# A change to a kernel

A Trainium2 kernel in raw Bass. Each change is traced through the code before it is run; then its result is given, and at the end why.

## The inputs

From the reference program:

~~~python
kernel_name = 'mk_dlrm_tower_d1_rec_r8_67cc8b'
~~~

The reference program's inputs, by name, type and shape:

~~~text
r_dense_x: float32 [2048, 128]
ids: int32 [2048, 26]
tbl_0: float32 [12500, 128]
tbl_1: float32 [1250, 128]
tbl_2: float32 [1000, 128]
tbl_3: float32 [125000, 128]
tbl_4: float32 [12500, 128]
tbl_5: float32 [1000, 128]
tbl_6: float32 [12500, 128]
tbl_7: float32 [1250, 128]
tbl_8: float32 [1000, 128]
tbl_9: float32 [1250, 128]
tbl_10: float32 [1000, 128]
tbl_11: float32 [12500, 128]
tbl_12: float32 [12500, 128]
tbl_13: float32 [1250, 128]
tbl_14: float32 [1250, 128]
tbl_15: float32 [12500, 128]
tbl_16: float32 [12500, 128]
tbl_17: float32 [1250, 128]
tbl_18: float32 [1250, 128]
tbl_19: float32 [1250, 128]
tbl_20: float32 [1250, 128]
tbl_21: float32 [1250, 128]
tbl_22: float32 [1250, 128]
tbl_23: float32 [1000, 128]
tbl_24: float32 [1250, 128]
tbl_25: float32 [1250, 128]
W_top1: float32 [479, 512]
b_top1: float32 [512]
W_top2: float32 [512, 256]
b_top2: float32 [256]
W_top3: float32 [256, 1]
~~~

## The kernel

This version passes the check below.

~~~python
from contextlib import ExitStack
import concourse.bass as bass
from concourse import mybir
F32 = mybir.dt.float32
F32R = mybir.dt.float32r
I32 = mybir.dt.int32
ALU = mybir.AluOpType
ACT = mybir.ActivationFunctionType
P = 128
NF = 26
NV = NF + 1
D = 128
B = 2048
TILES = 4
CS = TILES * P
CHUNKS = B // CS
HALF = TILES // 2
HS = HALF * P
QUAD = 32
Q = P // QUAD
GROUPS = P // Q
ROUND = 8
ROUNDS = GROUPS // ROUND
GG = NF // 2
PAIRS = NV * (NV - 1) // 2
G_OF = [(0, 5), (5, 11), (11, 26)]
KZ = len(G_OF)
K1 = KZ + 1
H1, H2 = 512, 256
N1, N2 = H1 // P, H2 // P
TURN = 4
LOOKED = {2: 8, 5: 8, 8: 8, 10: 8, 23: 8, 1: 10}
LF = list(LOOKED)
NL = len(LF)
LP = 125
PART = {f: LOOKED[f] // 2 for f in LF}
PARTS = max(PART.values())
TURNS = [(0, 3, 6, 9), (12, 15, 18, 21), (13, 16, 19, 22), (11, 14, 17, 20), (4, 7, 24, 25)]
ROWS = [f for t in TURNS for f in t]
NG = len(ROWS)
BATCHES = len(TURNS)
K_OF = [120, 111, 120, D]
LAST_POOL = range(0, NF, 3)
LAST_SP = [g for g in range(NF) if g not in LAST_POOL]
IDS = 3
PAIRS_STEP = 4
L20 = N1
L30 = L20 + N2
USES = L30 + 1
SPLITS = K1 + N1
L_FIRST = 8
STEPS = [
    "T0 L0 T1 L1 T2 L2 T3 L3 T4 L4 S3 L5 G0 L6 G1 L7 G2 G3".split(),
    "T0 L0 T1 L1 T2 L2 T3 L3 T4 S0 G0 S1 S2 E0 G1 E1 E2 G2 E3 E4 E5 G3 E6".split(),
]
LAST_STEPS = [
    "T0 T1 T2 T3 T4 S3 G0 G1 G2 G3".split(),
    "S0 S1 S2 E0 E1 E2 E3 E4 E5 E6 T0 T1 T2 T3 T4 G0 G1 G2 G3".split(),
]
FIRST_STEPS = "L0 L1 L2 L3 L4 L5 L6 L7 T0 L8 T1 L9 T2 L10 T3 L11 T4".split()
assert 2 * NL % IDS == 0 and len(FIRST_STEPS) == 2 * NL + BATCHES
assert N2 == 2 and NV <= QUAD and D == P and LP * max(LOOKED.values()) == 1250
assert sorted(ROWS + LF) == list(range(NF)) and TILES == 4 and USES == 7 and 2 * PARTS == 10
def pair_start(g):
    return g * NV - g * (g + 1) // 2
def k_rows(t):
    g0, g1 = G_OF[t]
    return pair_start(g0), pair_start(g1)
def runs(batch):
    out, at = [], 0
    while at < len(batch):
        n = 1
        while at + n < len(batch) and (n == 1 or batch[at + n] - batch[at + n - 1] == batch[at + 1] - batch[at]):
            n += 1
        out.append((at, batch[at], batch[at + 1] - batch[at] if n > 1 else 1, n))
        at += n
    return out
def in_first(c):
    return isinstance(c, int) and c == 0
def in_last(c):
    return isinstance(c, int) and c == CHUNKS - 1
def lookup_halves(c, k):
    if in_last(c) and k >= HALF:
        return []
    start = k // HALF * 2 * NL + (L_FIRST if k % HALF else 0)
    return [divmod(start + j, 2) for j in range(2 * NL - L_FIRST if k % HALF else L_FIRST)]
def tile_steps(c, k):
    halves = lookup_halves(c, k)
    for name in (LAST_STEPS if in_last(c) and k >= HALF else STEPS)[k % HALF]:
        kind, n = name[0], int(name[1:])
        if kind == "L":
            if halves:
                yield kind, *halves[n]
        elif in_first(c) and (kind in "SE" and k < HALF or kind == "T" and k == 0):
            continue
        else:
            yield kind, n, 0
def first_steps():
    for name in FIRST_STEPS:
        yield name[0], int(name[1:])
def tile_before(c, k):
    return (c, k - 1) if k else (c - 1, TILES - 1)
def half_before(c, k):
    return (c, 0) if k >= HALF else (c - 1, 1)
def build(nc, dense_t, ids, ids_t, tables, w1, b1, w2, b2, w3, y):
    with ExitStack() as ctx:
        def sb(name, shape, dt=F32):
            return ctx.enter_context(nc.sbuf_tensor(name, shape, dt))
        def psum(name, shape):
            return ctx.enter_context(nc.psum_tensor(name, shape, F32))
        def sem(name):
            return ctx.enter_context(nc.semaphore(name))
        idx = sb("idx", [P, TILES, NF], I32)
        rows = sb("rows", [P, 2, NG, D])
        xt = sb("xt", [P, TILES, P, QUAD])
        gram = sb("gram", [P, GG, HS])
        pairs = sb("pairs", [P, KZ, HS])
        whole = sb("whole", [P, 2, HS])
        h2 = whole
        z_hi = sb("z_hi", [P, K1, HS], F32R)
        z_lo = sb("z_lo", [P, K1, HS], F32R)
        h_hi = sb("h_hi", [P, N1, HS], F32R)
        h_lo = sb("h_lo", [P, N1, HS], F32R)
        dense_x = sb("dense_x", [P, HS])
        y_row = whole[0:1, 0, :]
        w1_hi = sb("w1_hi", [P, K1, H1], F32R)
        w1_lo = sb("w1_lo", [P, K1, H1], F32R)
        w2_hi = sb("w2_hi", [P, N1, H2], F32R)
        w2_lo = sb("w2_lo", [P, N1, H2], F32R)
        w3s = sb("w3s", [P, N2])
        b1s = sb("b1s", [P, N1])
        b2s = sb("b2s", [P, N2])
        ident = sb("ident", [P, P])
        table_at = {f: sum(LOOKED[g] for g in LF[:i]) for i, f in enumerate(LF)}
        table_hi = sb("table_hi", [LP, sum(LOOKED.values()), D], F32R)
        table_lo = sb("table_lo", [LP, sum(LOOKED.values()), D], F32R)
        masks = sb("masks", [LP, 2, PARTS, HS], F32R)
        ids_b = sb("ids_b", [LP, IDS, HS], I32)
        row_kind = {n: i for i, n in enumerate(sorted(set(LOOKED.values())))}
        row_int = sb("row_int", [LP, 2, PARTS * 2], I32)
        row_no = sb("row_no", [LP, 2, PARTS * 2])
        tables_in = xt[0:LP, HALF:TILES, :, :].rearrange("p t s f -> p (t s f)")
        weights_in = gram[:, :, :].rearrange("p g s -> p (g s)")
        w1z_in = weights_in[:, 0:KZ * H1].rearrange("p (c n) -> p c n", c=KZ)
        w1d_in = weights_in[:, KZ * H1:K1 * H1]
        w2_in = weights_in[:, K1 * H1:K1 * H1 + N1 * H2]
        turn_ps = psum("turn_ps", [P, TURN * P])
        look_ps = psum("look_ps", [P, TURN * P])
        gram_ps = psum("gram_ps", [P, 2, ROUND, P])
        shared_ps = psum("shared_ps", [P, 2, 2 * HS])
        s_idx = [sem(f"s_idx{k}") for k in range(TILES)]
        s_gathered = [sem(f"s_gathered{s}") for s in range(2)]
        s_tile_open = sem("s_tile_open")
        s_load_open = sem("s_load_open")
        s_dense = sem("s_dense")
        s_dense_used = sem("s_dense_used")
        s_weights = sem("s_weights")
        s_w_hi = sem("s_w_hi")
        s_w_lo = sem("s_w_lo")
        s_table = [sem(f"s_table{i}") for i in range(NL)]
        s_table_hi = sem("s_table_hi")
        s_table_lo = sem("s_table_lo")
        s_row_int = sem("s_row_int")
        s_row_no = sem("s_row_no")
        s_ids = [sem(f"s_ids{i}") for i in range(IDS)]
        s_mask = [sem(f"s_mask{e}") for e in range(2)]
        s_mask_used = sem("s_mask_used")
        s_zero = sem("s_zero")
        s_ident = sem("s_ident")
        s_pads = sem("s_pads")
        s_turned = [sem(f"s_turned{s}") for s in range(2)]
        s_xt = sem("s_xt")
        s_look = sem("s_look")
        s_look_taken = sem("s_look_taken")
        s_gram = [sem(f"s_gram{b}") for b in range(2)]
        s_gram_act = [sem(f"s_gram_act{b}") for b in range(2)]
        s_gram_dve = [sem(f"s_gram_dve{b}") for b in range(2)]
        s_shared = [sem(f"s_shared{b}") for b in range(2)]
        s_taken = [sem(f"s_taken{b}") for b in range(2)]
        s_pairs = [sem(f"s_pairs{b}") for b in range(2)]
        s_pairs_pool = sem("s_pairs_pool")
        s_pairs_upper = sem("s_pairs_upper")
        s_upper = sem("s_upper")
        s_split = sem("s_split")
        s_out = sem("s_out")
        def table_arrives(f):
            return tables_in[:, table_at[f] * D:(table_at[f] + LOOKED[f]) * D]
        def slot_tiles(c, k):
            return c * (TILES // 2) + k // 2
        def turned(c, k, n):
            return slot_tiles(c, k) * BATCHES + (n + 1)
        def batches(c, k, n):
            return c * (TILES * BATCHES) + (k * BATCHES + n + 1)
        def half_rounds(c, r):
            return c * (TILES * ROUNDS // 2) + r // 2
        def bank(h, u):
            return (h * USES + u) % 2
        def shared_uses(c, h, u):
            return c * USES + (h * USES + u) // 2
        def shared_done(eng, c, h, u):
            eng.wait_ge(s_shared[bank(h, u)], shared_uses(c, h, u) + 1)
        def taken(eng, c, h, u):
            for v in (u - 1, u):
                eng.wait_ge(s_taken[bank(h, v)], shared_uses(c, h, v) + 2)
        def splits(c, h, n):
            return c * (2 * SPLITS) + (h * SPLITS + n)
        def lookups(c, v):
            return c * (2 * NL) + (NL + v)
        def ids_value(c, v):
            return (c * (2 * NL // IDS) + ((NL + v) // IDS + 1)) * 16
        def turn_bank(c, k, i):
            return look_ps if in_last(c) and k >= HALF and i % 2 else turn_ps
        def load_ids(eng, c, v):
            f = LF[v % NL]
            at = c * CS + (v // NL + 1) * HS
            slot = (v + NL) % IDS
            eng.dma_start(ids_b[:, slot, :], ids_t[f:f + 1, bass.ds(at, HS)].to_broadcast([LP, HS])).then_inc(s_ids[slot], 16)
        def next_ids(eng, c, v):
            eng.wait_ge(s_mask[1], lookups(c, v) - IDS + 1)
            eng.sem_inc(s_load_open, 1)
            load_ids(eng, c, v)
        def load_dense(sp, c, h):
            sp.dma_start(dense_x[:], dense_t[:, bass.ds(c * CS + h * HS, HS)]).then_inc(s_dense, 16)
        def half_in_gram(eng, c, h):
            for r in ((h + 1) * HALF * ROUNDS - 2, (h + 1) * HALF * ROUNDS - 1):
                eng.wait_ge(s_gram_act[r % 2], half_rounds(c, r) + 2)
                eng.wait_ge(s_gram_dve[r % 2], half_rounds(c, r) + 2)
                eng.sem_inc(s_load_open, 1)
        def gram_row(h, half_g):
            return (half_g * 2 + h) * QUAD
        def lay_out_pairs(eng, h, gs, done):
            for g in gs:
                t = [g < g1 for _, g1 in G_OF].index(True)
                z = pair_start(g) - pair_start(G_OF[t][0])
                p0 = gram_row(h, g // GG)
                eng.dma_start(pairs[z:z + NF - g, t, :], gram[p0 + g + 1:p0 + NV, g % GG, :]).then_inc(done, 16)
        def open_pairs(sp, c, h):
            half_in_gram(sp, c, h)
            if not (in_first(c) and h == 0):
                sp.wait_ge(s_split, splits(c, h, K1 - SPLITS))
                sp.sem_inc(s_load_open, 1)
        def store_scores(sp, c, h):
            sp.wait_ge(s_taken[bank(h, L30)], shared_uses(c, h, L30) + 2)
            sp.sem_inc(s_load_open, 1)
            sp.dma_start(y[bass.ds(c * CS + h * HS, HS), :].rearrange("s o -> o s"), y_row).then_inc(s_out, 16)
        def pairs_laid_out(eng, c, h):
            if in_last(c) and h == 1:
                eng.wait_ge(s_pairs[h], c * (NF * 16) + len(LAST_SP) * 16)
                eng.wait_ge(s_pairs_pool, len(LAST_POOL) * 16)
            else:
                eng.wait_ge(s_pairs[h], (c + 1) * (NF * 16))
        block = ctx.enter_context(nc.Block())
        @block.sync
        def _(sp):
            def load_table(i):
                f = LF[i]
                for p0, p1 in ((0, 112), (112, LP)):
                    sp.dma_start(table_arrives(f)[p0:p1, :],
                                 tables[f].rearrange("(p k) d -> p (k d)", p=LP)[p0:p1, :]).then_inc(s_table[i], 16)
            for k in range(TILES):
                sp.dma_start(idx[:, k, :], ids[k * P:(k + 1) * P, :]).then_inc(s_idx[k], 16)
                if k == 0:
                    for v in range(IDS):
                        load_ids(sp, 0, v - NL)
                load_table(k)
            for i in range(TILES, NL):
                load_table(i)
            load_dense(sp, 0, 0)
            for t in range(KZ):
                z0, z1 = k_rows(t)
                sp.dma_start(w1z_in[0:z1 - z0, t, :], w1[z0:z1, :]).then_inc(s_weights, 16)
            sp.dma_start(w1d_in, w1[PAIRS:PAIRS + D, :]).then_inc(s_weights, 16)
            sp.dma_start(w2_in.rearrange("p (c n) -> p c n", c=N1),
                         w2.rearrange("(c p) n -> p c n", p=P)).then_inc(s_weights, 16)
            with nc.allow_non_contiguous_dma(reason="small vectors, one value per partition"):
                sp.dma_start(w3s[:], w3.rearrange("(c p) o -> p (c o)", p=P)).then_inc(s_weights, 16)
                sp.dma_start(b1s[:], b1.rearrange("(c p) -> p c", p=P)).then_inc(s_weights, 16)
                sp.dma_start(b2s[:], b2.rearrange("(c p) -> p c", p=P)).then_inc(s_weights, 16)
            for v in range(IDS - NL, IDS):
                next_ids(sp, 0, v)
            def chunk(c):
                for k in range(TILES):
                    pairs_now = k % HALF == 0 and not (in_first(c) and k == 0)
                    if pairs_now:
                        before = half_before(c, k)
                        open_pairs(sp, *before)
                    loads = [v + IDS for v, e in lookup_halves(c, k) if e == 0 and not (in_last(c) and v + IDS >= NL)]
                    for at in range(0, NF, PAIRS_STEP):
                        if pairs_now:
                            lay_out_pairs(sp, before[1], range(at, min(at + PAIRS_STEP, NF)), s_pairs[before[1]])
                        if loads:
                            next_ids(sp, c, loads.pop(0))
                    if k % HALF == 0 and not (in_first(c) and k <= HALF):
                        store_scores(sp, *half_before(before[0], before[1] * HALF))
                    if not in_last(c):
                        sp.wait_ge(s_gathered[k % 2], (slot_tiles(c, k) + 1) * (16 * NG))
                        sp.sem_inc(s_load_open, 1)
                        sp.dma_start(idx[:, k, :], ids[bass.ds((c + 1) * CS + k * P, P), :]).then_inc(s_idx[k], 16)
                    if k % HALF == 0 and not (in_last(c) and k >= HALF):
                        sp.wait_ge(s_dense_used, c * 2 + (k // HALF + 1))
                        sp.sem_inc(s_load_open, 1)
                        load_dense(sp, c, k // HALF + 1)
            chunk(0)
            with sp.Fori(1, CHUNKS - 1) as c:
                chunk(c)
            chunk(CHUNKS - 1)
            store_scores(sp, CHUNKS - 1, 0)
            half_in_gram(sp, CHUNKS - 1, 1)
            lay_out_pairs(sp, 1, LAST_SP, s_pairs[1])
            store_scores(sp, CHUNKS - 1, 1)
            sp.wait_ge(s_out, 16 * (2 * CHUNKS + 1))
        @block.gpsimd
        def _(pool):
            pool.memset(ident[:], 0.0).then_inc(s_zero, 1)
            pool.wait_ge(s_zero, 1)
            pool.affine_select(out=ident[:], in_=ident[:], compare_op=ALU.not_equal, fill=1.0, base=0,
                               pattern=[[-1, P]], channel_multiplier=1).then_inc(s_ident, 1)
            for n, i in row_kind.items():
                last = pool.iota(row_int[:, i, 0:n], pattern=[[1, n]], base=0, channel_multiplier=n)
            last.then_inc(s_row_int, 1)
            with pool.Fori(0, CHUNKS) as c:
                for k in range(TILES):
                    pool.wait_ge(s_idx[k], (c + 1) * 16)
                    pool.wait_ge(s_turned[k % 2], turned(c, k, 0))
                    pool.sem_inc(s_tile_open, 1)
                    for slot, f in enumerate(ROWS):
                        pool.indirect_dma_start(
                            rows[:, k % 2, slot, :], None, tables[f],
                            bass.IndirectOffsetOnAxis(ap=idx[:, k, f:f + 1], axis=0),
                        ).then_inc(s_gathered[k % 2], 16)
            half_in_gram(pool, CHUNKS - 1, 1)
            lay_out_pairs(pool, 1, LAST_POOL, s_pairs_pool)
        @block.tensor
        def _(pe):
            def turn(c, k, i):
                if i == 0:
                    pe.wait_ge(s_gathered[k % 2], (slot_tiles(c, k) + 1) * (16 * NG))
                two = in_last(c) and k >= HALF and i > 0
                if two:
                    pe.wait_ge(s_look_taken, lookups(c, NL) + 1)
                pe.wait_ge(s_xt, batches(c, k, i - 1 if two else i))
                for j, f in enumerate(TURNS[i]):
                    last = nc.tensor.transpose(turn_bank(c, k, i)[:, j * P:(j + 1) * P],
                                               rows[:, k % 2, ROWS.index(f), :], ident[:])
                last.then_inc(s_turned[k % 2], 1)
            def look_up(c, v, e):
                f = LF[v % NL]
                if e == 0:
                    pe.wait_ge(s_look_taken, lookups(c, v) + 1)
                pe.wait_ge(s_mask[e], lookups(c, v) + 1)
                for k in range(PART[f]):
                    for part in range(2):
                        first = e == 0 and k == 0 and part == 0
                        stop = e == 1 and k == PART[f] - 1 and part == 1
                        last = nc.tensor.matmul(look_ps[:, 0:HS],
                                                (table_hi, table_lo)[part][:, table_at[f] + e * PART[f] + k, :],
                                                masks[:, e, k, :],
                                                start=first, stop=stop)
                last.then_inc(s_look if e else s_mask_used, 1)
            def products(c, k, i):
                if i == 0:
                    if in_first(c) and k == 0:
                        pe.wait_ge(s_pads, 2)
                    pe.wait_ge(s_xt, batches(c, k, BATCHES))
                    if k % HALF == 0:
                        pe.wait_ge(s_look_taken, lookups(c, k // HALF * NL) + 1)
                r = k * ROUNDS + i
                pe.wait_ge(s_gram_act[r % 2], half_rounds(c, r) + 1)
                pe.wait_ge(s_gram_dve[r % 2], half_rounds(c, r) + 1)
                for j in range(ROUND):
                    grp = i * ROUND + j
                    last = nc.tensor.matmul(gram_ps[:, r % 2, j, 0:Q * NF],
                                            xt[:, k, grp * Q:(grp + 1) * Q, :].rearrange("p q f -> p (q f)"),
                                            xt[:, k, grp * Q:(grp + 1) * Q, 0:NF], start=True, stop=True)
                last.then_inc(s_gram[r % 2], 1)
            def split_products(out, terms):
                products_ = [(w, x) for (w_hi, w_lo), (x_hi, x_lo) in terms
                             for w, x in ((w_hi, x_hi), (w_hi, x_lo), (w_lo, x_hi))]
                for i, (w, x) in enumerate(products_):
                    last = nc.tensor.matmul(out, w, x, start=(i == 0), stop=(i == len(products_) - 1))
                return last
            def layer1(c, h, n):
                if n == 0:
                    if in_first(c) and h == 0:
                        pe.wait_ge(s_w_lo, K1 + 1)
                    pe.wait_ge(s_split, splits(c, h, K1))
                at = slice(n * P, (n + 1) * P)
                return split_products(shared_ps[:, bank(h, n), 0:HS],
                                      [((w1_hi[0:p, t, at], w1_lo[0:p, t, at]), (z_hi[0:p, t, :], z_lo[0:p, t, :]))
                                       for t, p in enumerate(K_OF)])
            def layer2(c, h, n):
                if n == 0:
                    pe.wait_ge(s_split, splits(c, h, SPLITS))
                at = slice(n * P, (n + 1) * P)
                return split_products(shared_ps[:, bank(h, L20 + n), 0:HS],
                                      [((w2_hi[:, t, at], w2_lo[:, t, at]),
                                        (h_hi[:, t, :], h_lo[:, t, :]))
                                       for t in range(N1)])
            def layer3(c, h):
                taken(pe, c, h, L30 - 1)
                for t in range(N2):
                    last = nc.tensor.matmul(shared_ps[0:1, bank(h, L30), 0:HS], w3s[:, t:t + 1], h2[:, t, :],
                                            start=(t == 0), stop=(t == N2 - 1))
                return last
            def end_step(c, h, u):
                pe.wait_ge(s_taken[bank(h, u)], shared_uses(c, h, u) + 1)
                if u < L20:
                    last = layer1(c, h, u)
                elif u < L30:
                    last = layer2(c, h, u - L20)
                else:
                    last = layer3(c, h)
                last.then_inc(s_shared[bank(h, u)], 1)
            for slot in range(2):
                pe.sem_inc(s_turned[slot], 1)
            pe.wait_ge(s_ident, 1)
            for kind, n in first_steps():
                if kind == "T":
                    turn(0, 0, n)
                else:
                    v, e = divmod(n, 2)
                    pe.wait_ge(s_table_lo, v + 1)
                    look_up(0, v - NL, e)
            def chunk(c):
                for k in range(TILES):
                    for kind, n, e in tile_steps(c, k):
                        if kind == "T":
                            turn(c, k, n)
                        elif kind == "L":
                            look_up(c, n, e)
                        elif kind == "G":
                            products(c, k, n)
                        elif kind == "E":
                            end_step(*half_before(c, k), n)
            chunk(0)
            with pe.Fori(1, CHUNKS - 1) as c:
                chunk(c)
            chunk(CHUNKS - 1)
            for u in range(USES):
                end_step(CHUNKS - 1, 1, u)
        def take_round(eng, copy, c, k, i, quads, done):
            r = k * ROUNDS + i
            if in_first(c) and r == 0:
                eng.wait_ge(s_w_lo, K1 + 1)
            if k % HALF == 0 and i == 0 and not in_first(c):
                eng.wait_ge(s_pairs[k // HALF], c * (NF * 16))
            eng.wait_ge(s_gram[r % 2], half_rounds(c, r) + 1)
            for q in quads:
                p0 = q * QUAD
                for half_g in range(2):
                    to, at = gram_row(k // HALF, half_g), q * NF + half_g * GG
                    last = copy(gram[to:to + NV, :, bass.ds(k % HALF * P + i * ROUND * Q + q, ROUND, Q)].rearrange("p g s -> p s g"),
                                gram_ps[p0:p0 + NV, r % 2, :, at:at + GG])
            last.then_inc(done[r % 2], 1)
        @block.scalar
        def _(act):
            act.sem_inc(s_xt, 1)
            act.sem_inc(s_look_taken, 1)
            for b in range(2):
                act.sem_inc(s_gram_act[b], 1)
                act.sem_inc(s_taken[b], 1)
            act.sem_inc(s_out, 16)
            def take_batch(c, k, i):
                act.wait_ge(s_turned[k % 2], turned(c, k, i + 1))
                if k % HALF == 0 and i == 0:
                    h = k // HALF
                    act.wait_ge(s_dense, c * 32 + (h + 1) * 16)
                    nc.scalar.copy(xt[:, k:k + HALF, :, NF],
                                   dense_x[:].rearrange("p (k s) -> p k s", k=HALF)).then_inc(s_dense_used, 1)
                for at, f, step, n in runs(TURNS[i]):
                    last = nc.scalar.copy(xt[:, k, :, f:f + (n - 1) * step + 1:step].rearrange("p s f -> p f s"),
                                          turn_bank(c, k, i)[:, at * P:(at + n) * P].rearrange("p (f s) -> p f s", f=n))
                last.then_inc(s_xt, 1)
            def take_lookup(c, v):
                k = 0 if v < 0 or v >= NL else HALF
                if in_first(c) and v == 0:
                    act.wait_ge(s_table_lo, NL)
                act.wait_ge(s_look, lookups(c, v) + 1)
                nc.scalar.copy(xt[:, k:k + HALF, :, LF[v % NL]],
                               look_ps[:, 0:HS].rearrange("p (k s) -> p k s", k=HALF)).then_inc(s_look_taken, 1)
            def upper_table(i):
                f = LF[i]
                act.wait_ge(s_table[i], 32)
                at, n = table_at[f], LOOKED[f]
                nc.scalar.copy(table_hi[:, at:at + n, :].rearrange("p k d -> p (k d)"), table_arrives(f)).then_inc(s_table_hi, 1)
            for i in range(2):
                upper_table(i)
            for kind, n in first_steps():
                if kind == "T":
                    take_batch(0, 0, n)
                elif n % 2 == 0 and n // 2 + 2 < NL:
                    upper_table(n // 2 + 2)
                elif n % 2 == 1:
                    take_lookup(0, n // 2 - NL)
            act.wait_ge(s_weights, 16 * (KZ + 5))
            for t in range(KZ):
                nc.scalar.copy(w1_hi[0:K_OF[t], t, :], w1z_in[0:K_OF[t], t, :]).then_inc(s_w_hi, 1)
            nc.scalar.copy(w1_hi[:, KZ, :], w1d_in).then_inc(s_w_hi, 1)
            nc.scalar.copy(w2_hi[:, :, :].rearrange("p c n -> p (c n)"), w2_in).then_inc(s_w_hi, 1)
            def upper_part(c, h, t):
                if t < KZ:
                    pairs_laid_out(act, c, h)
                    nc.scalar.copy(z_hi[0:K_OF[t], t, :], pairs[0:K_OF[t], t, :]).then_inc(s_pairs_upper, 1)
            def end_step(c, h, u):
                b = bank(h, u)
                shared_done(act, c, h, u)
                if u < L20:
                    if u == 0:
                        act.wait_ge(s_out, c * 32 + (h + 1) * 16)
                    if u >= 2:
                        act.wait_ge(s_split, splits(c, h, K1 + u - 1))
                    last = nc.scalar.activation(whole[:, u % 2, :], shared_ps[:, b, 0:HS], ACT.Relu, bias=b1s[:, u:u + 1])
                elif u < L30:
                    n = u - L20
                    last = nc.scalar.activation(h2[:, n, :], shared_ps[:, b, 0:HS], ACT.Relu, bias=b2s[:, n:n + 1])
                else:
                    last = nc.scalar.copy(y_row, shared_ps[0:1, b, 0:HS])
                last.then_inc(s_taken[b], 1)
            def chunk(c):
                for k in range(TILES):
                    for kind, n, e in tile_steps(c, k):
                        if kind == "T":
                            take_batch(c, k, n)
                        elif kind == "L" and e == 1:
                            take_lookup(c, n)
                        elif kind == "S":
                            upper_part(*half_before(c, k), n)
                        elif kind == "G":
                            take_round(act, nc.scalar.copy, c, k, n, (0, 1, 2), s_gram_act)
                        elif kind == "E":
                            end_step(*half_before(c, k), n)
            chunk(0)
            with act.Fori(1, CHUNKS - 1) as c:
                chunk(c)
            chunk(CHUNKS - 1)
            for t in range(KZ):
                upper_part(CHUNKS - 1, 1, t)
            for u in range(USES):
                end_step(CHUNKS - 1, 1, u)
        @block.vector
        def _(dve):
            for b in range(2):
                dve.sem_inc(s_gram_dve[b], 1)
            dve.wait_ge(s_row_int, 1)
            for n, i in row_kind.items():
                last = nc.vector.tensor_copy(row_no[:, i, 0:n], row_int[:, i, 0:n])
            last.then_inc(s_row_no, 1)
            dve.wait_ge(s_row_no, 1)
            def lower(lo, whole_, hi):
                return nc.vector.tensor_tensor(lo, whole_, hi.bitcast(F32), ALU.subtract)
            def mask(c, v, e):
                f = LF[v % NL]
                slot = (v + NL) % IDS
                if e == 0:
                    dve.wait_ge(s_ids[slot], ids_value(c, v))
                if v > -NL:
                    dve.wait_ge(s_look if e else s_mask_used, lookups(c, v))
                for k in range(PART[f]):
                    at = e * PART[f] + k
                    last = nc.vector.tensor_scalar(masks[:, e, k, :], ids_b[:, slot, :],
                                                   row_no[:, row_kind[LOOKED[f]], at:at + 1], None, ALU.is_equal)
                last.then_inc(s_mask[e], 1)
            def lower_table(i):
                f = LF[i]
                dve.wait_ge(s_table[i], 32)
                dve.wait_ge(s_table_hi, i + 1)
                at, n = table_at[f], LOOKED[f]
                lower(table_lo[:, at:at + n, :].rearrange("p k d -> p (k d)"), table_arrives(f),
                      table_hi[:, at:at + n, :].rearrange("p k d -> p (k d)")).then_inc(s_table_lo, 1)
            nc.vector.memset(xt[:, 0:HALF, :, NV:QUAD], 0.0).then_inc(s_pads, 1)
            for i in range(NL):
                mask(0, i - NL, 0)
                lower_table(i)
                mask(0, i - NL, 1)
            for e in range(2):
                mask(0, 0, e)
            dve.wait_ge(s_weights, 16 * (KZ + 5))
            dve.wait_ge(s_w_hi, K1 + 1)
            for t in range(KZ):
                lower(w1_lo[0:K_OF[t], t, :], w1z_in[0:K_OF[t], t, :], w1_hi[0:K_OF[t], t, :]).then_inc(s_w_lo, 1)
            lower(w1_lo[:, KZ, :], w1d_in, w1_hi[:, KZ, :]).then_inc(s_w_lo, 1)
            lower(w2_lo[:, :, :].rearrange("p c n -> p (c n)"), w2_in,
                  w2_hi[:, :, :].rearrange("p c n -> p (c n)")).then_inc(s_w_lo, 1)
            dve.wait_ge(s_table_lo, NL)
            nc.vector.memset(xt[:, HALF:TILES, :, NV:QUAD], 0.0).then_inc(s_pads, 1)
            def split(c, h, n, hi, lo, whole_):
                nc.vector.tensor_copy(hi, whole_).then_inc(s_upper, 1)
                dve.wait_ge(s_upper, c * (2 * (1 + N1)) + h * (1 + N1) + (n + 1))
                lower(lo, whole_, hi).then_inc(s_split, 1)
            def split_input(c, h, t):
                if t == KZ:
                    def by_tile(x):
                        return x.rearrange("p (k s) -> p k s", k=HALF)
                    split(c, h, 0, by_tile(z_hi[:, t, :]), by_tile(z_lo[:, t, :]),
                          xt[:, h * HALF:(h + 1) * HALF, :, NF])
                else:
                    pairs_laid_out(dve, c, h)
                    dve.wait_ge(s_pairs_upper, c * (2 * KZ) + (h * KZ + t + 1))
                    lower(z_lo[0:K_OF[t], t, :], pairs[0:K_OF[t], t, :], z_hi[0:K_OF[t], t, :]).then_inc(s_split, 1)
            def end_step(c, h, u):
                if u < L20:
                    dve.wait_ge(s_taken[bank(h, u)], shared_uses(c, h, u) + 2)
                    split(c, h, 1 + u, h_hi[:, u, :], h_lo[:, u, :], whole[:, u % 2, :])
            def chunk(c):
                for k in range(TILES):
                    for kind, n, e in tile_steps(c, k):
                        if kind == "L":
                            v1, e1 = divmod(2 * n + e + 2, 2)
                            if not (in_last(c) and v1 >= NL):
                                mask(c, v1, e1)
                        elif kind == "S":
                            split_input(*half_before(c, k), n)
                        elif kind == "G":
                            take_round(dve, nc.vector.tensor_copy, c, k, n, (3,), s_gram_dve)
                        elif kind == "E":
                            end_step(*half_before(c, k), n)
            chunk(0)
            with dve.Fori(1, CHUNKS - 1) as c:
                chunk(c)
            chunk(CHUNKS - 1)
            for t in (KZ, *range(KZ)):
                split_input(CHUNKS - 1, 1, t)
            for u in range(USES):
                end_step(CHUNKS - 1, 1, u)
_INS = ["ids"] + [f"tbl_{f}" for f in range(NF)] + ["W_top1", "b_top1", "W_top2", "b_top2", "W_top3"]
def kernel(**inputs):
    import numpy as np
    import concourse.bacc as bacc
    from concourse.bass_utils import run_bass_kernel_spmd as run
    nc = bacc.Bacc("TRN2", target_bir_lowering=False, num_devices=1)
    given = {name: inputs[name] for name in _INS}
    given["dense_t"] = inputs["r_dense_x"].T
    given["ids_t"] = inputs["ids"].T
    arrays, a = {}, {}
    for name, x in given.items():
        x = np.ascontiguousarray(x)
        arrays[f"in_{name}"] = x
        a[name] = nc.dram_tensor(f"in_{name}", x.shape, mybir.dt.from_np(x.dtype), kind="ExternalInput").ap()
    y = nc.dram_tensor("out_y", (B, 1), F32, kind="ExternalOutput").ap()
    build(nc, a["dense_t"], a["ids"], a["ids_t"], [a[f"tbl_{f}"] for f in range(NF)], a["W_top1"], a["b_top1"],
          a["W_top2"], a["b_top2"], a["W_top3"], y)
    r = run(nc, [arrays], core_ids=[0])
    return r.results[0]["out_y"]
~~~

## The check

Each version is built for the chip and then run in the instruction-level simulator with its race detector on. The run must end, and the outputs must be finite and agree with the reference within bounds. A version can fail by a data race, a semaphore race, a deadlock, NaN or inf, wrong values, a read of memory that it has not written, or a refusal by the build. The simulator fills memory that was never written with NaN and refuses most reads of bytes that still belong to an earlier tile.

## Change 1, to the kernel above

~~~diff
--- before.py
+++ after.py
@@ -51,11 +51,11 @@
 L_FIRST = 8
 STEPS = [
     "T0 L0 T1 L1 T2 L2 T3 L3 T4 L4 S3 L5 G0 L6 G1 L7 G2 G3".split(),
-    "T0 L0 T1 L1 T2 L2 T3 L3 T4 S0 G0 S1 S2 E0 G1 E1 E2 G2 E3 E4 E5 G3 E6".split(),
+    "T0 L0 T1 L1 T2 L2 T3 T4 L3 S0 S1 S2 G0 G1 E0 E1 E2 E3 G2 E4 E5 G3 E6".split(),
 ]
 LAST_STEPS = [
     "T0 T1 T2 T3 T4 S3 G0 G1 G2 G3".split(),
-    "S0 S1 S2 E0 E1 E2 E3 E4 E5 E6 T0 T1 T2 T3 T4 G0 G1 G2 G3".split(),
+    "T0 T1 T2 T3 T4 S0 S1 S2 G0 G1 G2 G3 E0 E1 E2 E3 E4 E5 E6".split(),
 ]
 FIRST_STEPS = "L0 L1 L2 L3 L4 L5 L6 L7 T0 L8 T1 L9 T2 L10 T3 L11 T4".split()
 assert 2 * NL % IDS == 0 and len(FIRST_STEPS) == 2 * NL + BATCHES
@@ -234,11 +234,11 @@
                 z = pair_start(g) - pair_start(G_OF[t][0])
                 p0 = gram_row(h, g // GG)
                 eng.dma_start(pairs[z:z + NF - g, t, :], gram[p0 + g + 1:p0 + NV, g % GG, :]).then_inc(done, 16)
-        def open_pairs(sp, c, h):
-            half_in_gram(sp, c, h)
+        def open_pairs(eng, c, h):
+            half_in_gram(eng, c, h)
             if not (in_first(c) and h == 0):
-                sp.wait_ge(s_split, splits(c, h, K1 - SPLITS))
-                sp.sem_inc(s_load_open, 1)
+                eng.wait_ge(s_split, splits(c, h, K1 - SPLITS))
+                eng.sem_inc(s_load_open, 1)
         def store_scores(sp, c, h):
             sp.wait_ge(s_taken[bank(h, L30)], shared_uses(c, h, L30) + 2)
             sp.sem_inc(s_load_open, 1)
@@ -304,9 +304,9 @@
             with sp.Fori(1, CHUNKS - 1) as c:
                 chunk(c)
             chunk(CHUNKS - 1)
+            open_pairs(sp, CHUNKS - 1, 1)
+            lay_out_pairs(sp, 1, LAST_SP, s_pairs[1])
             store_scores(sp, CHUNKS - 1, 0)
-            half_in_gram(sp, CHUNKS - 1, 1)
-            lay_out_pairs(sp, 1, LAST_SP, s_pairs[1])
             store_scores(sp, CHUNKS - 1, 1)
             sp.wait_ge(s_out, 16 * (2 * CHUNKS + 1))
         @block.gpsimd
@@ -328,7 +328,7 @@
                             rows[:, k % 2, slot, :], None, tables[f],
                             bass.IndirectOffsetOnAxis(ap=idx[:, k, f:f + 1], axis=0),
                         ).then_inc(s_gathered[k % 2], 16)
-            half_in_gram(pool, CHUNKS - 1, 1)
+            open_pairs(pool, CHUNKS - 1, 1)
             lay_out_pairs(pool, 1, LAST_POOL, s_pairs_pool)
         @block.tensor
         def _(pe):
~~~

### Trace

1. Hunks in the diff's order.
 - `STEPS[1]` (k = 1 and 3, except the last k = 3): L3 goes after T4, S0 S1 S2 become adjacent, and G0 G1 precede E0..E3. It touches `look_ps`, `turn_ps`, `gram_ps`, `shared_ps`, `xt`, `z_hi/z_lo`, `whole`, `h_hi/h_lo`.
 - `LAST_STEPS[1]` (c = 3, k = 3): T, S and G now come before E0..E6.
 - `open_pairs`: parameter renamed to `eng`, so the pool may call it.
 - SP tail: `open_pairs(3,1)` and the SP share of the pairs come before `store_scores(3,0)`. Touches `pairs`, `whole`, `s_split`, `s_taken`, `s_out`.
 - Pool tail: `half_in_gram` becomes `open_pairs`, adding a wait on `s_split`.

2. Step counts. STEPS[1] still has T0..T4, L0..L3, S0..S2, G0..G3 and E0..E6, once each. `lookup_halves` gives 4 halves for odd k, so `halves[n]` with n up to 3 is legal. The last list has five T, three S, four G and seven E, with S3 at k = 2 in `LAST_STEPS[0]`. Every semaphore total that these steps raise is therefore unchanged.

3. L3 after T4 at k = 1. Halves are 8..11, so L3 is v = 5, e = 1. PE waits `s_mask[e]` for `lookups(c,5)+1`; DVE made that mask at L1. T4 on PE waits `s_xt` for T3, which ACT takes without any DVE result. DVE at L3 makes mask(6,1) after `s_look >= lookups(c,6)`, met by PE's L3. Could L3's accumulation be cut by T4? L2 opens v = 5 with start in `look_ps`; T4 writes `turn_ps`, another bank, as `in_last(c) and k >= HALF` is false there. The group survives. ACT takes T4 and then L3, the same order as PE. The first reader of that column, `products(c,2,0)`, waits `s_look_taken` for `lookups(c,NL)+1`. At k = 3, v = 11 goes to `xt[:, 0:2]`; the products of k = 0 and 1 precede it on PE, and matmuls complete in program order by the Trainium skill's "TensorE: Matmul & The Clock Gate".

4. S0 S1 S2 before G0 at k = 1 and 3. ACT waits `pairs_laid_out`, copies z_hi[t] and increments `s_pairs_upper`; DVE waits `c*6 + h*3 + t + 1`. Could SP be stuck before laying those pairs? For k = 3 they are half (c,0), laid by SP at k = 2 after rounds 14 and 15 of k = 0..1 (G2, G3 at k = 1), all earlier in the common order. Its id waits at k = 2 reach at most v = 12, needing the mask of v = 9, made by DVE at L5 of k = 2. That precedes S0, so no cycle forms.

5. z_hi overwrite. The last old readers are the previous half's layer-1 matmuls. ACT has passed that half's E3, which waited `shared_done`. DVE's S3 at k = 2 follows its own E3 of the earlier half, which waited `s_taken`. Both are ordered on every trip.

6. Interleave G0 G1 E0 E1 E2 E3 G2 E4 E5 G3 E6. PE's G2 waits the takings of G0; its G3 waits those of G1. ACT and DVE do both before E0. PE's E0 waits `splits(c,h,4)`: S3 plus S0..S2. PE's E2 waits the taking of E0. ACT's E2 waits `splits(K1+1)`, DVE's split of E0. PE's E4 waits all 8 splits; DVE does E0..E3 before G2, so nothing DVE must do later is needed. E6 waits the takings of E4 and E5. Every wait listed here names an earlier item of one shared order, so these waits alone cannot deadlock; ACT's E0 also waits `s_out`, which SP's store raises.

7. `whole` and `h2` are one buffer. ACT's E2 rewrites slot 0 after DVE has split E0; E3 rewrites slot 1 after `K1+2`. ACT's E4 rewrites slot 0 only after PE's E4, which waited 8 splits. E6 writes `y_row` after layer 3 has read h2. The moved G steps do not touch it. h_hi is rewritten by DVE after `s_taken` of the new half's E0, and PE finished the old layer 2 before that.

8. PSUM. turn takes 1 bank, look 1, gram 4 and shared 2. G0 and G1 use different pairs of banks. ACT and DVE read quads 0..2 and quad 3, separate quadrants, which the Trainium skill's "PSUM — Partial Sum Buffer" allows at once. E steps use `shared_ps` banks alternately behind `s_taken`. Moving E past G creates no shared bank.

9. Last k = 3, T first. T0 goes to `turn_ps` and waits `batches(3,3,0)`, all of k = 2. T1 goes to `look_ps`, waits `batches(3,3,0)` too, and `s_look_taken >= 36+6+6+1 = 49`. Produced: 1 initial, 6 up front, 36 in three chunks, 6 in the last, 49 in all. T2 waits T0 taken, T3 waits T1 taken. The gathers for this tile need k = 1's transposes and SP's load of `idx`, and pool issues them before its tail. No E step feeds them.

10. Last k = 3, G before E. Rounds 12..15 need xt of tile 3 and earlier gram takings. Gram columns go to the half-1 partitions, whose old reads were waited for at k = 2 with `s_pairs[1] >= 3*416`. After G3 both `half_in_gram` counts for r = 14, 15 are reachable without E steps.

11. Does laying out half (3,1) now overwrite `pairs` while half (3,0) is read? Both SP and pool wait `s_split >= splits(3,1,-4) = 48+8-4 = 52`. Half (3,0) starts at 48, and its S3, S0, S1, S2 bring 52. The S2 lower waited `s_pairs_upper`, so ACT's reads of all three blocks are also done. The same chain orders the old DMA writes, since DVE waited the full `s_pairs[0]` count. The buffer is free, even with E0 of (3,0) pending, since layer 1 reads z_hi/z_lo.

12. Is the new pool wait open to a semaphore race? `s_split` is incremented by DVE alone, in order. `s_load_open` is incremented by SP and pool, as `half_in_gram(pool)` already did, and no line waits on it. With c the Python int 3, `in_first(c)` is false and the value is static.

13. SP tail. After the layout, `store_scores(3,0)` waits `s_taken[0] >= shared_uses(3,0,6)+2 = 24+2 = 26`, met by ACT's E6 of (3,0). ACT then does the tail S steps and waits `s_out >= 96+32 = 128` at E0 of (3,1). That is 16 initial plus 7 stores, the seventh being (3,0). SP's layout needs no E step and its store needs only ACT's E6, which precedes the `s_out` wait. No cycle, and `y_row` is not rewritten before it is stored. The final wait of 16*9 = 144 matches 8 stores plus the initial 16.

14. Tail reads. `pairs_laid_out` for (3,1) waits `3*416 + 17*16` on `s_pairs[1]` and 9*16 on the pool semaphore; 17 and 9 rows are issued. The tail S3 reads `xt[:, 2:4, :, NF]`, unwritten since k = 2. ACT writes z_hi after its own E6; DVE writes after E3 of (3,0). Both follow layer 1.

15. First chunk: k = 0 and 1 skip S and E, leaving T, L and G for k = 1; k = 3 runs the steady order for (0,0), whose `open_pairs` skips the split wait because nothing was in `pairs` earlier.

16. Weighing: the riskiest new access is the early DMA into `pairs` for half (3,1), ahead of the end steps of (3,0). It is closed by `eng.wait_ge(s_split, splits(c, h, K1 - SPLITS))`, now on both issuers. The second is E0 of (3,1) against the moved store, closed by the `s_out` wait of 128. No fault was found, so the forecast is a pass.

Verdict before the run: it passes the check (chance of passing: 94 in 100).

### Result

The version passed the check.

## Why change 1 passed

A near version failed with a data race:

~~~text
RaceCondition: Single-core race (core 0)
WRITE(pairs) without proper synchronization with prior op READ(pairs) which is Activation instruction #608, but this WRITE is only synchronized with Activation instructions through #607. The current op is SDMA packets on SWDGE queue 0 (qPoolDynamic) engines 0,1,2,3,4,5,6,7,8,9,10,11,12 (#320 on engine 0).
Prior Instruction I-3889 : ACT TensorCopy wait:S[s_pairs0]>=1664 out=[dt.float32r@z_hi_set:[[1024, 120], [1, 256]]] in=[dt.float32@pairs_set:[[768, 120], [1, 256]]]  update:S[s_pairs_upper]++1
[cut]
~~~

From that version to this one:

~~~diff
--- before.py
+++ after.py
@@ -56,5 +56,5 @@
 LAST_STEPS = [
     "T0 T1 T2 T3 T4 S3 G0 G1 G2 G3".split(),
-    "T0 T1 T2 T3 T4 G0 G1 G2 G3 S0 S1 S2 E0 E1 E2 E3 E4 E5 E6".split(),
+    "T0 T1 T2 T3 T4 S0 S1 S2 G0 G1 G2 G3 E0 E1 E2 E3 E4 E5 E6".split(),
 ]
 FIRST_STEPS = "L0 L1 L2 L3 L4 L5 L6 L7 T0 L8 T1 L9 T2 L10 T3 L11 T4".split()
@@ -235,9 +235,9 @@
                 p0 = gram_row(h, g // GG)
                 eng.dma_start(pairs[z:z + NF - g, t, :], gram[p0 + g + 1:p0 + NV, g % GG, :]).then_inc(done, 16)
-        def open_pairs(sp, c, h):
-            half_in_gram(sp, c, h)
+        def open_pairs(eng, c, h):
+            half_in_gram(eng, c, h)
             if not (in_first(c) and h == 0):
-                sp.wait_ge(s_split, splits(c, h, K1 - SPLITS))
-                sp.sem_inc(s_load_open, 1)
+                eng.wait_ge(s_split, splits(c, h, K1 - SPLITS))
+                eng.sem_inc(s_load_open, 1)
         def store_scores(sp, c, h):
             sp.wait_ge(s_taken[bank(h, L30)], shared_uses(c, h, L30) + 2)
@@ -305,7 +305,7 @@
                 chunk(c)
             chunk(CHUNKS - 1)
+            open_pairs(sp, CHUNKS - 1, 1)
+            lay_out_pairs(sp, 1, LAST_SP, s_pairs[1])
             store_scores(sp, CHUNKS - 1, 0)
-            half_in_gram(sp, CHUNKS - 1, 1)
-            lay_out_pairs(sp, 1, LAST_SP, s_pairs[1])
             store_scores(sp, CHUNKS - 1, 1)
             sp.wait_ge(s_out, 16 * (2 * CHUNKS + 1))
@@ -329,5 +329,5 @@
                             bass.IndirectOffsetOnAxis(ap=idx[:, k, f:f + 1], axis=0),
                         ).then_inc(s_gathered[k % 2], 16)
-            half_in_gram(pool, CHUNKS - 1, 1)
+            open_pairs(pool, CHUNKS - 1, 1)
             lay_out_pairs(pool, 1, LAST_POOL, s_pairs_pool)
         @block.tensor
~~~

The riskiest access is the last layout into `pairs`, half (3,1), while half (3,0) may still be read. In the near version, `LAST_STEPS` put G3 before S0, and the pool waited only in `half_in_gram`. That wait covers the takings of rounds 14 and 15 and says nothing about later S steps.

The message shows this: the DMA on `qPoolDynamic` is ordered through Activation #607, while #608 copies `pairs` to `z_hi` under `S[s_pairs0]>=1664`. That value is 4*416, the wait of half (3,0). #608 is likely its S0, and #607 likely the last taking. SP was covered there by `store_scores(sp, CHUNKS - 1, 0)`, which waits for E6.

Here `eng.wait_ge(s_split, splits(c, h, K1 - SPLITS))` demands 48+8-4 = 52 on both issuers. Half (3,0) reaches 52 only after all four of its input splits, and each lower of a `pairs` block waited on `s_pairs_upper`, so the ACT and DVE reads are both finished. S0..S2 also precede G0..G3 again, so the final takings follow those reads on each engine. By the code, either edge looks sufficient. The starting kernel passed with only the order S0..S2 before G0..G3 behind the pool's `half_in_gram`, though its E steps also came earlier; the pool's `s_split` wait was not run without that order. The rule, that a rewrite needs proper synchronization with the prior read, is the message's.

On a chip. No chip run of this version is shown, and a pass in the simulator leaves that open.

The trace in hindsight. The forecast was right. Step 11 decided it: 52 on `s_split` closes every read of half (3,0).

Step 4 is false in "after rounds 14 and 15 of k = 0..1". For h = 0, `half_in_gram` takes r = 1*2*4-2 = 6 and 7; rounds 14 and 15 belong to half 1. Its conclusion stands, since G2 and G3 at k = 1 are rounds 6 and 7.

The other recounts agree with the code: 49 on `s_look_taken`, 26 on `s_taken[0]`, 128 and 144 on `s_out`, 17 and 9 rows. The result settles the doubts about deadlock in steps 4, 6 and 13, and about the early DMA into `pairs`, for the simulated run.

To carry over. When steps are reordered so that readers of a buffer move relative to an event a DMA issuer waits on, check for each issuing queue that its wait still implies the last read of the old contents. A wait that proves the DMA's source is ready does not prove that its destination is free.
